# A change to a kernel

A Trainium2 kernel in raw Bass. Each change is traced through the code before it is run; then its result is given, and at the end why.

## The inputs

From the reference program:

~~~python
kernel_name = 'mk_flamingo_gated_d4_seqx_r8_f28f54'
~~~

The reference program's inputs, by name, type and shape:

~~~text
x: float32 [8, 256, 128]
ctx_768: float32 [8, 256, 96]
mask_BxS_bk0: bool [8, 256]
mask_BxS2_bf1: bool [8, 256]
mask_BxS2_bk0: bool [8, 256]
g_xattn: float32 [4]
g_ffn: float32 [4]
L0_xattn_Wq: float32 [128, 128]
L0_xattn_Wkv: float32 [256, 96]
L0_ffn_w_gate: float32 [512, 128]
L0_ffn_w_up: float32 [512, 128]
L0_ffn_w_down: float32 [128, 512]
L1_xattn_g_norm: float32 [128]
L1_xattn_Wq: float32 [128, 512]
L1_xattn_Wkv: float32 [96, 1024]
L1_xattn_null_kv: float32 [2, 64]
L1_xattn_q_scale: float32 [64]
L1_xattn_k_scale: float32 [64]
L1_xattn_Wo: float32 [512, 128]
L1_xattn_g_out: float32 [128]
L1_ffn_norm1_w: float32 [128]
L1_ffn_norm2_w: float32 [128]
L1_ffn_Wq: float32 [128, 128]
L1_ffn_Wdkv: float32 [64, 128]
L1_ffn_Wuk: float32 [128, 64]
L1_ffn_Wuv: float32 [128, 64]
L1_ffn_Wo: float32 [128, 128]
L1_ffn_ln_g: float32 [64]
L1_ffn_ln_b: float32 [64]
L1_ffn_gate_w: float32 [4, 128]
L1_ffn_gate_b: float32 [4]
L1_ffn_W1: float32 [4, 512, 128]
L1_ffn_b1: float32 [4, 512]
L1_ffn_W2: float32 [4, 128, 512]
L1_ffn_b2: float32 [4, 128]
L2_xattn_Wq: float32 [128, 128]
L2_xattn_bq: float32 [128]
L2_xattn_Wkv: float32 [256, 96]
L2_xattn_bkv: float32 [256]
L2_xattn_Wo: float32 [128, 128]
L2_xattn_bo: float32 [128]
L2_ffn_gate_w: float32 [16, 128]
L2_ffn_w_gate: float32 [16, 128, 64]
L2_ffn_w_up: float32 [16, 128, 64]
L2_ffn_w_down: float32 [16, 64, 128]
L2_ffn_sw_gate: float32 [128, 64]
L2_ffn_sw_up: float32 [128, 64]
L2_ffn_sw_down: float32 [64, 128]
L3_xattn_ln_x_g: float32 [96]
L3_xattn_ln_x_b: float32 [96]
L3_xattn_ln_l_g: float32 [128]
L3_xattn_ln_l_b: float32 [128]
L3_xattn_qn_g: float32 [64]
L3_xattn_kn_g: float32 [64]
L3_xattn_Wq: float32 [128, 128]
L3_xattn_Wkv: float32 [256, 96]
L3_xattn_Wlkv: float32 [256, 128]
L3_xattn_Wo: float32 [128, 128]
L3_xattn_bo: float32 [128]
L3_ffn_gate_w: float32 [8, 128]
L3_ffn_w1: float32 [8, 128, 256]
L3_ffn_w2: float32 [8, 256, 128]
L3_ffn_w3: float32 [8, 128, 256]
~~~

## The kernel

This version passes the check below. Parts that the changes do not touch are left out, as marked.

~~~python
from collections import namedtuple
from contextlib import ExitStack
import concourse.bass as bass
from concourse import mybir
F32 = mybir.dt.float32
BF16 = mybir.dt.bfloat16
U8 = mybir.dt.uint8
U32 = mybir.dt.uint32
ALU = mybir.AluOpType
ACT = mybir.ActivationFunctionType
AX_X = mybir.AxisListType.X
P = 128
B, S, D = 8, 256, 128
# ... lines 14 to 17 left out
SMAX0, ST0, OUT0, MISC = 0, 2, 4, 6
# ... lines 19 to 21 left out
    def after(self, b, k=None):
# ... lines 23 to 107 left out
def ln_signals(K, turned=True):
    names = dict(stats="ln_stats_ready", rstd="ln_rstd_ready", xn="xn_ready")
    if turned:
        names.update(xnT_ps="xnT_in_psum", xnT="xnT_ready")
    return {k: K.rising(name, 1) for k, name in names.items()}
LN_STEPS = 2 * T
def dve_layernorm(K, dve, chain, s, b, u, dst=None):
# ... lines 115 to 127 left out
def dve_ln_rows(K, dve, chain, s, b, u, dst=None):
# ... lines 129 to 136 left out
def pool_rstd(K, pool, s, b, u, mask=None):
# ... lines 138 to 156 left out
def act_xn_transposed(K, act, s, b, u, bank, scale=1.0):
# ... lines 158 to 194 left out
        self.K, self.name, self.sem = K, name, K.sem(name)
# ... lines 196 to 236 left out
def skewed_tiles(K, ctx, name, values=3, probs=2 * HG, wide=2 * S, given={}, misc=MISC):
# ... lines 238 to 252 left out
    h["oT"] = sb("outT", [P, G, S])
    h["rec"] = sb("inverse_sums", [P, 2, H])
    h["o"] = sb("attention_out", [P, 2, T * D])
    return h
def skewed_signals(K, projected, biased):
    s = ln_signals(K)
    s.update({k: K.rising("signal_" + k, n) for k, n in dict(ks=1, qs=1, v=1, ke_high=1, qe_high=1, ke=1, qe=1, kT_ps=1, kT=1, qT_ps=1, qT=1, smax_ps=H,
              smax=H, qm=1, qmT_ps=1, qmT=1, st_ps=H, p=H, ob=2, o=2).items()})
    s["kv_ps"], s["q_ps"] = K.rising("signal_kv_ps", 1), K.rising("signal_q_ps", 1)
    s["mixed"], s["oT"] = K.rising("signal_mix", G), K.rising("signal_oT", 2)
    if projected:
        s.update({k: K.rising("signal_" + k, 1) for k in ("woT_ps", "woT", "wo_ps")})
        s["rows_out"] = K.rising("signal_out_banks", 1)
    if biased:
        s["x"] = K.rising("signal_y", 1)
    return s
def pool_clear_expanded(K, pool, h, steps):
    nc = K.nc
    nc.gpsimd.memset(h["qe"][:, :, :, 24:E], 0.0)
    nc.gpsimd.memset(h["ke"][:, :, :, 27:E], 0.0)
    nc.gpsimd.memset(h["ke"][:, :, :, 24:27], 1.0).then_inc(steps.sem, 1)
    pool.wait_ge(steps.sem, steps.next())
def dve_clear_values(K, dve, h, cleared):
    nc = K.nc
    for i in range(h["ve"].shape[1]):
        nc.vector.memset(h["ve"][:, i, :, DH + 1:E], 0.0)
        last = nc.vector.memset(h["ve"][:, i, :, DH:DH + 1], 1.0)
    last.then_inc(cleared.sem, 1)
def pool_split(K, pool, s, h, b, rows, dst, places, low):
    nc, u = K.nc, b % 2
    src = h[rows][:, u].rearrange("p (h e) -> p h e", e=DH)
    parts = parts_of(h, dst, u)
    pool.wait_ge(s[rows].sem, s[rows].after(b))
    nc.gpsimd.tensor_copy(parts[:, :, places], src.unsqueeze(2).broadcast_to([P, T * H, 2, DH])).then_inc(s[dst + "_high"].sem, 1)
    pool.wait_ge(s[dst + "_high"].sem, s[dst + "_high"].after(b))
    nc.gpsimd.tensor_tensor(parts[:, :, low], src, parts[:, :, 0], ALU.subtract).then_inc(s[dst].sem, 1)
def pool_split_k(K, pool, s, h, b):
    pool_split(K, pool, s, h, b, "ks", "ke", slice(0, 3, 2), 1)
def pool_split_q(K, pool, s, h, b):
    if b >= 2:
        pool.wait_ge(s["qmT_ps"].sem, s["qmT_ps"].after(b - 2))
        K.nc.gpsimd.memset(h["qe"][:, b % 2, :, 24:27], 0.0)
    pool_split(K, pool, s, h, b, "qs", "qe", slice(0, 2), 2)
def pool_place_max(K, pool, steps, s, h, b):
    nc, u = K.nc, b % 2
    qe = h["qe"][:, u].rearrange("p (t h) e -> p t h e", t=T)
    pool.wait_ge(s["smax"].sem, s["smax"].after(b))
    nc.gpsimd.tensor_copy(qe[:, :, :, 24], h["nm"][:, u]).then_inc(steps.sem, 1)
    pool.wait_ge(steps.sem, steps.next())
    nc.gpsimd.tensor_tensor(h["nr"][:], h["nm"][:, u], qe[:, :, :, 24], ALU.subtract).then_inc(steps.sem, 1)
    pool.wait_ge(steps.sem, steps.next())
    nc.gpsimd.tensor_copy(qe[:, :, :, 25], h["nr"][:]).then_inc(steps.sem, 1)
    pool.wait_ge(steps.sem, steps.next())
    nc.gpsimd.tensor_tensor(qe[:, :, :, 26], h["nr"][:], qe[:, :, :, 25], ALU.subtract).then_inc(s["qm"].sem, 1)
def pe_turn_k(K, pe, s, h, b):
    pe.wait_ge(s["v"].sem, s["v"].after(b))
    pe.wait_ge(s["ke"].sem, s["ke"].after(b))
    pe_turn_heads(K, pe, h["ke"], b % 2, h["misc"]).then_inc(s["kT_ps"].sem, 1)
def pe_turn_q(K, pe, s, h, b):
    pe.wait_ge(s["qe"].sem, s["qe"].after(b))
    pe_turn_heads(K, pe, h["qe"], b % 2, MISC + 1).then_inc(s["qT_ps"].sem, 1)
def pe_turn_q_and_max(K, pe, s, h, b):
    pe.wait_ge(s["qT"].sem, s["qT"].after(min(b + 1, B - 1)))
    pe.wait_ge(s["qm"].sem, s["qm"].after(b))
    pe_turn_heads(K, pe, h["qe"], b % 2, MISC + 1).then_inc(s["qmT_ps"].sem, 1)
def act_take_kT(K, act, s, h, b):
    act.wait_ge(s["kT_ps"].sem, s["kT_ps"].after(b))
    K.nc.scalar.activation(h["kT"][:, b % 3].rearrange("p g n -> p (g n)"), K.PS[:, h["misc"], :].bitcast(BF16), ACT.Copy).then_inc(s["kT"].sem, 1)
def dve_take_qT(K, dve, s, h, b, bank=MISC + 1):
    dve.wait_ge(s["qT_ps"].sem, s["qT_ps"].after(b))
    K.nc.vector.tensor_copy(h["qT"][:, b % 3].rearrange("p g n -> p (g n)"), K.PS[:, bank, :].bitcast(BF16)).then_inc(s["qT"].sem, 1)
def dve_take_qmT(K, dve, s, h, b):
    dve.wait_ge(s["qmT_ps"].sem, s["qmT_ps"].after(b))
    K.nc.vector.tensor_copy(h["qT"][:, b % 3].rearrange("p g n -> p (g n)"), K.PS[:, h["misc"] + 1, :].bitcast(BF16)).then_inc(s["qmT"].sem, 1)
def pe_hold_clock(K, bank, products):
    for _ in range(products):
        K.nc.tensor.matmul(K.PS[:, bank, :], K.identb[:], K.pick_pairs[:].rearrange("p c n -> p (c n)"), start=True, stop=True)
def pe_hold_clock_early(K, bank, products):
    ones = K.f3_constants["ones"]
    for _ in range(products):
# ... lines 333 to 338 stand in the diff
    nc = K.nc
    c, m = scored(b, n)
    if alive(c):
        if m == 0:
            pe.wait_ge(s["kT"].sem, s["kT"].after(c))
            pe.wait_ge(s["qT"].sem, s["qT"].after(c))
        if (c, m) >= (0, 2):
            pe.wait_ge(s["smax"].sem, s["smax"].after(c, m - 1))
    if alive(b):
        if n == 0:
            pe.wait_ge(s["qmT"].sem, s["qmT"].after(b))
        if (b, n) >= (0, 2):
            pe.wait_ge(s["p"].sem, s["p"].after(b, n - 1))
    for t in range(T):
        if alive(c):
            g, r = head_strip(m)
            mm = nc.tensor.matmul(K.PS[:, SMAX0 + m % 2, t * S:(t + 1) * S], h["qT"][r, c % 3, g, t * P:(t + 1) * P], h["kT"][r, c % 3, g, :],
                                  start=True, stop=True)
            if t == T - 1:
                mm.then_inc(s["smax_ps"].sem, 1)
        if alive(b):
            g, r = head_strip(n)
            mm = nc.tensor.matmul(K.PS[:, ST0 + n % 2, t * S:(t + 1) * S], h["kT"][r, b % 3, g, t * P:(t + 1) * P], h["qT"][r, b % 3, g, :],
                                  start=True, stop=True)
            if t == T - 1:
                mm.then_inc(s["st_ps"].sem, 1)
def dve_head_max(K, dve, s, h, b, n):
    dve.wait_ge(s["smax_ps"].sem, s["smax_ps"].after(b, n + 1))
    K.nc.vector.tensor_reduce(h["nm"][:, b % 2, :, n], K.PS[:, SMAX0 + n % 2, :].rearrange("p (t n) -> p t n", t=T),
                              AX_X, ALU.max, negate=True).then_inc(s["smax"].sem, 1)
def act_head_probs(K, act, s, h, b, n):
    act.wait_ge(s["st_ps"].sem, s["st_ps"].after(b, n + 1))
    if n % HG == 0 and (b, n) >= (0, 2 * HG):
        act.wait_ge(s["mixed"].sem, s["mixed"].after(b, n // HG - 1))
    K.nc.scalar.activation(h["p"][:, n % (2 * HG)], K.PS[:, ST0 + n % 2, :], ACT.Exp).then_inc(s["p"].sem, 1)
def pe_mix_group(K, pe, s, h, b, g):
    nc = K.nc
    pe.wait_ge(s["p"].sem, s["p"].after(b, HG * (g + 1)))
    if b >= 1 and g == 0:
        pe.wait_ge(s["o"].sem, s["o"].after(b - 1, 1))
    if b >= 1 and g == 2:
        pe.wait_ge(s["o"].sem, s["o"].after(b - 1))
    if g == 0:
        pe.wait_ge(s["v"].sem, s["v"].after(b))
    for kt in range(T):
        for j in range(HG):
            n = g * HG + j
            mm = nc.tensor.matmul(K.PS[E * j:E * (j + 1), OUT0 + g // 2, (g % 2) * S:(g % 2 + 1) * S], h["ve"][:, b % 3, kt * H + n, :],
                                  h["p"][:, n % (2 * HG), kt * S:(kt + 1) * S], start=kt == 0, stop=kt == T - 1)
    mm.then_inc(s["mixed"].sem, 1)
def act_take_outT(K, act, s, h, b, half):
    act.wait_ge(s["mixed"].sem, s["mixed"].after(b, 2 * half + 2))
    K.nc.scalar.activation(h["oT"][:, 2 * half:2 * half + 2, :].rearrange("p g n -> p (g n)"), K.PS[:, OUT0 + half, :], ACT.Copy) \
        .then_inc(s["oT"].sem, 1)
def pe_turn_out_half(K, pe, s, h, b, half):
    pe.wait_ge(s["oT"].sem, s["oT"].after(b, half + 1))
    for t in range(T):
        for k in range(2):
            mm = K.nc.tensor.transpose(K.PS[:, OUT0 + half, t * S + k * P:t * S + (k + 1) * P], h["oT"][:, 2 * half + k, t * P:(t + 1) * P], K.ident[:])
    mm.then_inc(s["ob"].sem, 1)
def dve_normalise_half(K, dve, steps, s, h, b, half, gate):
    nc, hs = K.nc, slice(half * H // 2, (half + 1) * H // 2)
    dve.wait_ge(s["ob"].sem, s["ob"].after(b, half + 1))
    ob = K.PS[:, OUT0 + half, :].rearrange("p (i e) -> p i e", e=E)
    nc.vector.reciprocal(h["rec"][:, half], ob[:, :, DH]).then_inc(steps.sem, 1)
    dve.wait_ge(steps.sem, steps.next())
    o = h["o"][:, b % 2].rearrange("p (t h e) -> p t h e", t=T, e=DH)[:, :, hs]
    rec = h["rec"][:, half].unsqueeze(2).broadcast_to([P, H, DH])
    if gate is None:
        nc.vector.tensor_tensor(o, ob[:, :, 0:DH], rec, ALU.mult).then_inc(s["o"].sem, 1)
    else:
        nc.vector.scalar_tensor_tensor(o, ob[:, :, 0:DH], gate, rec, ALU.mult, ALU.mult).then_inc(s["o"].sem, 1)
def pe_keep_busy(K, h, b, bank):
    kT = h["kT"][:, b % 3].rearrange("p g n -> p (g n)")
    K.nc.tensor.matmul(K.PS[:, bank, :], kT[:, 2 * S:2 * S + P], kT[:, 0:2 * S], start=True, stop=True)
def cross_attention_programs(K, ctx, name, layer, wq, wkv, loaded, mask=None, bias=None, wo=None, load_all=None, rows_done=None):
    nc = K.nc
    s = skewed_signals(K, wo is not None, wo is not None)
    scale = DH ** -0.5
    tg = K.gates[:, layer:layer + 1]
# ... lines 419 to 421 left out
    def gpsimd(pool):
        steps = Steps(K, "pool_step")
        pool_clear_expanded(K, pool, h, steps)
        if load_all is not None:
# ... lines 426 to 436 left out
        for b, n in slots(3):
            if load_all is not None and (b, n) == (-1, 0):
# ... lines 439 to 461 left out
    def vector(dve):
        inputs, more = loaded(name), loaded("more") if load_all is not None else None
        steps = Steps(K, "vector_prep_step")
        if load_all is not None:
# ... lines 466 to 470 left out
        if load_all is not None:
# ... lines 472 to 477 left out
        if load_all is not None:
            nc.vector.memset(K.ctxT[C:C + 1, :], 1.0)
        for b, n in slots(3):
            c, m = scored(b, n)
            if alive(c):
                dve_head_max(K, dve, s, h, c, m)
            if n == 0 and 1 <= b + 3 < B:
                if more is not None and b + 3 == 1:
                    dve.wait_ge(more[1], more[0])
                if rows_done is not None:
                    dve.wait_ge(rows_done.sem, rows_done.after(b + 3))
                dve_row_stats(K, dve, steps, s, b + 3)
            if n == 6 and alive(b - 1):
                dve_normalise_half(K, dve, steps, s, h, b - 1, 1, None if wo is not None else tg)
            if n == 8 and alive(b + 2):
                dve_take_qT(K, dve, s, h, b + 2)
            if n == 13 and alive(b + 1):
                dve_take_qmT(K, dve, s, h, b + 1)
            if n == 11 and alive(b - 1) and wo is not None:
                rows = K.X[:, (b - 1) * S:b * S].rearrange("p (t d) -> p t d", t=T)
                dve.wait_ge(s["wo_ps"].sem, s["wo_ps"].after(b - 1))
                dve.wait_ge(s["x"].sem, s["x"].after(b - 1))
                nc.vector.tensor_tensor(rows, K.PS[:, MISC, S:2 * S].rearrange("p (t d) -> p t d", t=T), rows, ALU.add) \
                    .then_inc(s["rows_out"].sem, 1)
            if n == 14 and alive(b):
                dve_normalise_half(K, dve, steps, s, h, b, 0, None if wo is not None else tg)
            yield
    def scalar(act):
        inputs, more = loaded(name), loaded("more") if load_all is not None else None
        if load_all is not None:
            turns = loaded("x0_turns")
            act.wait_ge(turns[1], turns[0])
            nc.scalar.activation(K.gates[:], K.g_all[:], ACT.Tanh)
        if bias is not None:
            act.wait_ge(inputs[1], inputs[0])
            nc.scalar.activation(wq[:], wq[:], ACT.Identity, scale=scale).then_inc(scaled.sem, 1)
            nc.scalar.activation(bias["q"][:], bias["q"][:], ACT.Identity, scale=scale).then_inc(scaled.sem, 1)
            nc.scalar.activation(wo[:], wo[:], ACT.Identity, scale=tg).then_inc(scaled.sem, 1)
            nc.scalar.activation(bias["o"][:], bias["o"][:], ACT.Identity, scale=tg).then_inc(scaled.sem, 1)
            yield
        for b, n in slots(3):
            if alive(b):
                act_head_probs(K, act, s, h, b, n)
            c = b + 2
            if n == 0 and alive(c):
                act.wait_ge(s["kv_ps"].sem, s["kv_ps"].after(c))
                nc.scalar.activation(h["ks"][:, c % 2].rearrange("p (t d) -> p t d", t=T),
                                     K.PS[:, MISC, :].rearrange("p (t n) -> p t n", t=T)[:, :, 0:D], ACT.Copy).then_inc(s["ks"].sem, 1)
            if n == 2 and alive(c):
                act.wait_ge(s["xnT_ps"].sem, s["xnT_ps"].after(c))
                nc.scalar.activation(K.norm["xnT"][:, c % 2, :], K.PS[:, MISC + 1, 0:S], ACT.Copy).then_inc(s["xnT"].sem, 1)
            if n == 2 and alive(b - 1):
                act_take_outT(K, act, s, h, b - 1, 1)
            if n == 5 and alive(c):
                if c >= 3:
                    act.wait_ge(s["mixed"].sem, s["mixed"].after(c - 3))
                if c == 0:
                    act.wait_ge(cleared.sem, cleared.after(0))
                nc.scalar.activation(h["ve"][:, c % 3, :, 0:DH].rearrange("p (t h) e -> p t h e", t=T),
                                     K.PS[:, MISC, :].rearrange("p (t n) -> p t n", t=T)[:, :, D:2 * D].rearrange("p t (h e) -> p t h e", e=DH),
                                     ACT.Copy).then_inc(s["v"].sem, 1)
            if n == 4 and alive(c):
                act.wait_ge(s["q_ps"].sem, s["q_ps"].after(c))
                nc.scalar.activation(h["qs"][:, c % 2], K.PS[:, MISC + 1, S:2 * S], ACT.Copy).then_inc(s["qs"].sem, 1)
            if n == 7 and alive(c):
                act_take_kT(K, act, s, h, c)
            if n == 10 and alive(b - 1) and wo is not None:
                act.wait_ge(s["woT_ps"].sem, s["woT_ps"].after(b - 1))
                nc.scalar.activation(h["oT"][:, 2], K.PS[:, MISC, 0:S], ACT.Copy).then_inc(s["woT"].sem, 1)
            if n == 10 and alive(b):
                act_take_outT(K, act, s, h, b, 0)
            yield
    def tensor(pe):
        inputs, more = loaded(name), loaded("more") if load_all is not None else None
        if rows_done is not None:
            yield
        if load_all is not None:
            pe_hold_clock_early(K, OUT0, HEAD_HOLDS[0])
        pe.wait_ge(inputs[1], inputs[0])
        if load_all is None:
            pe.wait_ge(scaled.sem, scaled.after(0))
        for b, n in slots(3):
            c = b + 2
# ... lines 561 to 568 stand in the diff
                pe_mix_group(K, pe, s, h, *group)
            if n == 0 and alive(c):
                if c >= 1:
                    pe.wait_ge(s["kT"].sem, s["kT"].after(c - 1))
                if more is not None and c == 1:
                    pe.wait_ge(more[1], more[0])
                if c >= 4 and wo is not None:
                    pe.wait_ge(s["rows_out"].sem, s["rows_out"].after(c - 4))
                for t in range(T):
                    mm = nc.tensor.matmul(K.PS[:, MISC, t * 2 * D:(t + 1) * 2 * D], K.ctxT[0:keys, c * S + t * P:c * S + (t + 1) * P], wkv[:],
                                          start=True, stop=True)
                mm.then_inc(s["kv_ps"].sem, 1)
            if n == 1 and alive(c):
                if c >= 2:
                    pe.wait_ge(s["qmT"].sem, s["qmT"].after(c - 2))
                elif c == 1:
                    pe.wait_ge(s["qT"].sem, s["qT"].after(0))
                pe.wait_ge(s["xn"].sem, s["xn"].after(c))
                for t in range(T):
                    mm = nc.tensor.transpose(K.PS[:, MISC + 1, t * P:(t + 1) * P], K.norm["xn"][:, c % 2, t], K.ident[:])
                mm.then_inc(s["xnT_ps"].sem, 1)
            if n == 4 and alive(c):
                pe.wait_ge(s["xnT"].sem, s["xnT"].after(c))
                for t in range(T):
                    mm = nc.tensor.matmul(K.PS[:, MISC + 1, S + t * D:S + (t + 1) * D], K.norm["xnT"][:, c % 2, t * P:(t + 1) * P], wq[:],
                                          start=True, stop=True)
                mm.then_inc(s["q_ps"].sem, 1)
            if n == 7 and alive(c):
                pe_turn_k(K, pe, s, h, c)
            if n == 4 and alive(b - 1):
                pe_turn_out_half(K, pe, s, h, b - 1, 1)
            if n == 8 and alive(c):
                pe_turn_q(K, pe, s, h, c)
            if n == 8 and alive(b - 1) and wo is not None:
                pe.wait_ge(s["kT"].sem, s["kT"].after(min(c, B - 1)))
                pe.wait_ge(s["o"].sem, s["o"].after(b - 1))
                for t in range(T):
                    mm = nc.tensor.transpose(K.PS[:, MISC, t * P:(t + 1) * P], h["o"][:, (b - 1) % 2, t * P:(t + 1) * P], K.ident[:])
                mm.then_inc(s["woT_ps"].sem, 1)
            if n == 12 and alive(b - 1) and wo is not None:
                pe.wait_ge(s["woT"].sem, s["woT"].after(b - 1))
                for t in range(T):
                    mm = nc.tensor.matmul(K.PS[:, MISC, S + t * D:S + (t + 1) * D], h["oT"][:, 2, t * P:(t + 1) * P], wo[:],
                                          start=True, stop=True)
                mm.then_inc(s["wo_ps"].sem, 1)
            if n == 13 and alive(b + 1):
                pe_turn_q_and_max(K, pe, s, h, b + 1)
            if n == 12 and alive(b):
                pe_turn_out_half(K, pe, s, h, b, 0)
            if wo is None and alive(b):
                last = min(c, B - 1)
                if n in (9, 12):
                    pe.wait_ge(s["kT"].sem, s["kT"].after(last))
                    pe_keep_busy(K, h, b, MISC)
            yield
    return Programs(s, gpsimd, vector, scalar, tensor)
def cross_attention_layer(K, name, layer, wq, wkv, loaded, mask=None, bias=None, wo=None, load_all=None):
    with ExitStack() as ctx:
        own = cross_attention_programs(K, ctx, name, layer, wq, wkv, loaded, mask, bias, wo, load_all)
        with K.nc.Block() as block:
            if load_all is not None:
                @block.sync
                def _(sp):
                    load_all(sp)
            @block.gpsimd
            def _(pool):
                finish(own.gpsimd(pool))
            @block.vector
            def _(dve):
                finish(own.vector(dve))
            @block.scalar
            def _(act):
                finish(own.scalar(act))
            @block.tensor
            def _(pe):
                finish(own.tensor(pe))
F0 = 512
F0C = F0 // P
def quantised_ffn_layer(K, W, loaded, clear):
    nc = K.nc
# ... lines 649 to 653 left out
    with ExitStack() as ctx:
# ... lines 655 to 667 left out
        with nc.Block() as block:
# ... lines 669 to 672 left out
            def _(dve):
# ... lines 674 to 702 left out
                def rows_out(b):
                    dve.wait_ge(s["down_ps"].sem, s["down_ps"].after(b))
                    dve.wait_ge(s["back"].sem, s["back"].after(b))
                    for t in range(T):
                        x = K.X[:, b * S + t * P:b * S + (t + 1) * P]
                        nc.vector.scalar_tensor_tensor(x, K.PS[:, OUT0 + b % 2, t * D:(t + 1) * D], dd[:, b % 3, t:t + 1], x, ALU.mult, ALU.add)
# ... lines 709 to 793 left out
            def _(pe):
# ... lines 795 to 815 left out
                def down(b):
                    pe.wait_ge(s["hqT"].sem, s["hqT"].after(b))
                    for t in range(T):
                        for c in range(F0C):
                            mm = nc.tensor.matmul(K.PS[:, OUT0 + b % 2, t * D:(t + 1) * D], hqT[:, t, c], wq[:, 2, c * D:(c + 1) * D],
# ... lines 821 to 880 left out
def normed_attention_programs(K, ctx, W, loaded, work):
# ... lines 882 to 925 left out
    def vector(dve):
# ... lines 927 to 950 left out
        def normalise(b, half):
            u, hs = b % 2, slice(4 * half, 4 * half + 4)
            ps = K.PS[:, OUT0:OUT0 + T, 0:4 * V1].rearrange("p t (h e) -> p t h e", e=V1)
# ... lines 954 to 1122 left out
    def scalar(act):
# ... lines 1124 to 1138 left out
        for b, n in halves(3, 4):
            c, m = behind(b, n, PROBS_AT)
            if alive(c):
# ... lines 1142 to 1145 left out
                nc.scalar.activation(p[:, m % 4], K.PS[:, ST0 + m % 2, :], ACT.Exp).then_inc(s["p"].sem, 1)
# ... lines 1147 to 1189 left out
    def tensor(pe):
# ... lines 1191 to 1222 left out
        def score_pair_T(b, c):
# ... lines 1224 to 1228 left out
            for kt in range(T):
                for j in range(2):
                    nc.tensor.matmul(K.PS[:, ST0 + j, kt * S:(kt + 1) * S], kT[strip(j), b % 3, c, kt * P:(kt + 1) * P], qT[strip(j), b % 3, c, :],
                                     start=True, stop=False)
                for j in range(2):
                    mm = nc.tensor.matmul(K.PS[:, ST0 + j, kt * S:(kt + 1) * S], K.pick_pairs[strip(j), c, :], mT[strip(j), b % 2], start=False, stop=True)
            mm.then_inc(s["st_ps"].sem, 1)
        def mix_pair(b, c):
# ... lines 1237 to 1243 left out
            for j in range(2):
                at = (2 * (c % 2) + j) * V1
                for t in range(T):
                    for kt in range(T):
                        mm = nc.tensor.matmul(K.PS[:, OUT0 + t, at:at + V1], p[:, (2 * c + j) % 4, kt * S + t * P:kt * S + (t + 1) * P],
# ... lines 1249 to 1255 left out
        for b, n in halves(3, 4):
            if (b + 3) * H1 + n < HELD1:
                pe_hold_clock(K, ST0, 2)
# ... lines 1259 to 1352 left out
def latent_attention_programs(K, ctx, W, loaded, rows_done, given, aux_free, top_free):
# ... lines 1354 to 1450 left out
    def vector(dve):
# ... lines 1452 to 1500 left out
        for b, n in slots(4):
# ... lines 1502 to 1513 left out
            if n == 0 and alive(b - 2):
                y1 = K.Y[:, (b - 2) * S:(b - 1) * S]
                dve.wait_ge(s["wo_ps"].sem, s["wo_ps"].after(b - 2))
                nc.vector.tensor_tensor(y1, K.PS[:, OUT0 + 1, S:2 * S], y1, ALU.add).then_inc(s["rows_out"].sem, 1)
# ... lines 1518 to 1537 left out
    def scalar(act):
# ... lines 1539 to 1546 left out
        for b, n in slots(4):
            if alive(b):
# ... lines 1549 to 1551 left out
                nc.scalar.activation(h["p"][:, (b * H + n) % PROBS], K.PS[:, ST0 + n % 2, 0:WIDE], ACT.Exp).then_inc(s["p"].sem, 1)
# ... lines 1553 to 1584 left out
            if n == 12 and alive(b - 1):
                act.wait_ge(s["woT_ps"].sem, s["woT_ps"].after(b - 1))
                nc.scalar.activation(h["oT"][:, 2], K.PS[:, OUT0 + 1, 0:S], ACT.Copy).then_inc(s["woT"].sem, 1)
# ... lines 1588 to 1590 left out
    def tensor(pe):
# ... lines 1592 to 1596 left out
        def score_pair(b, n):
# ... lines 1598 to 1611 left out
            if alive(b):
                nc.tensor.matmul(K.PS[:, ST0 + n % 2, :].rearrange("p (t n) -> p t n", t=T)[:, :, 0:P], hidden[:],
                                 K.identb[:].unsqueeze(1).broadcast_to([P, T, P]), start=True, stop=False, skip_group_check=True)
            for t in range(T):
# ... lines 1616 to 1621 left out
                if alive(b):
                    g, r = head_strip(n)
                    mm = nc.tensor.matmul(K.PS[:, ST0 + n % 2, t * S:t * S + (T - t) * P], h["kT"][r, b % 3, g, t * P:(t + 1) * P],
# ... lines 1625 to 1627 left out
        def mix_group(b, g):
# ... lines 1629 to 1635 left out
            for kt in range(T):
                for j in range(HG):
                    n = g * HG + j
                    mm = nc.tensor.matmul(K.PS[E * j:E * (j + 1), OUT0 + g // 2, (g % 2) * S + kt * P:(g % 2 + 1) * S],
# ... lines 1640 to 1642 left out
        for b, n in slots(4):
# ... lines 1644 to 1681 left out
            if n == 11 and alive(b - 1):
                pe.wait_ge(s["o"].sem, s["o"].after(b - 1))
                for t in range(T):
                    mm = nc.tensor.transpose(K.PS[:, OUT0 + 1, t * P:(t + 1) * P], h["o"][:, (b - 1) % 2, t * P:(t + 1) * P], K.ident[:])
# ... lines 1686 to 1697 left out
            if n == 15 and alive(b - 1):
                pe.wait_ge(s["woT"].sem, s["woT"].after(b - 1))
                for t in range(T):
                    mm = nc.tensor.matmul(K.PS[:, OUT0 + 1, S + t * D:S + (t + 1) * D], h["oT"][:, 2, t * P:(t + 1) * P], W["f1_wo"][:],
# ... lines 1702 to 1795 left out
def expert_gate_programs(K, t, s, W, keys_read, queries_read, maxima_read, rows_done):
# ... lines 1797 to 1925 left out
    def tensor(pe):
# ... lines 1927 to 1964 left out
        pe_hold_clock(K, ST0, HOLD_BEFORE1)
# ... lines 1966 to 2000 left out
def expert_programs(K, t, s, W):
# ... lines 2002 to 2019 left out
    def vector(dve):
# ... lines 2021 to 2025 left out
        def biased(j):
# ... lines 2027 to 2030 left out
            nc.vector.tensor_tensor(t["out"][:, o], K.PS[:, OUT0 + j % 2, 0:T * D].rearrange("p (t d) -> p t d", t=T),
# ... lines 2032 to 2061 left out
    def tensor(pe):
# ... lines 2063 to 2081 left out
        def down(j):
# ... lines 2083 to 2086 left out
            for k in range(T):
                for c in range(CE1):
                    mm = nc.tensor.matmul(K.PS[:, OUT0 + j % 2, k * D:(k + 1) * D], hidden(j, c)[:, k * P:(k + 1) * P],
                                          weights(j)[:, HE1 + c * D:HE1 + (c + 1) * D], start=c == 0, stop=c == CE1 - 1)
            mm.then_inc(s["down"].sem, 1)
        pe_hold_clock(K, ST0, HOLD_BEFORE1)
# ... lines 2093 to 2102 left out
        pe_hold_clock(K, ST0, HOLD_AFTER1)
# ... lines 2104 to 2129 left out
def routed_ffn_programs(K, tiles, W, loaded, rows_done, maxima_read, turned_read):
# ... lines 2131 to 2136 left out
    OUT, WB, PREP = OUT0, OUT0 + 1, MISC + 1
# ... lines 2138 to 2384 left out
def perceiver_attention_programs(K, ctx, W, loaded, rows_done, prep_read, gates_read):
# ... lines 2386 to 2411 left out
    def vector(dve):
# ... lines 2413 to 2435 left out
        def normalise(b):
            mixed = K.PS[:, OUT0 + b % 2, 0:T * H3 * V3].rearrange("p (t h e) -> p t h e", t=T, h=H3)
# ... lines 2438 to 2457 left out
        for b, n in quarters(4, 5):
# ... lines 2459 to 2465 left out
            if n == 0 and alive(b - 4):
# ... lines 2467 to 2469 left out
                nc.vector.tensor_tensor(x, K.PS[:, OUT0 + (b - 4) % 2, S:2 * S], x, ALU.add).then_inc(s["out_banks"].sem, 1)
# ... lines 2471 to 2545 left out
    def scalar(act):
# ... lines 2547 to 2549 left out
        for b, n in quarters(4, 5):
            c, m = (b * U3 + n - PROBS3) // U3, (b * U3 + n - PROBS3) % U3
            if alive(c):
                bank = K.PS[:, ST0 + m % 2, :]
# ... lines 2554 to 2587 left out
            if n == 2 and alive(b - 3):
                act.wait_ge(s["oT_ps"].sem, s["oT_ps"].after(b - 3))
                nc.scalar.activation(oT[:, (b - 3) % 2], K.PS[:, OUT0 + (b - 3) % 2, 0:S], ACT.Copy).then_inc(s["oT"].sem, 1)
# ... lines 2591 to 2597 left out
    def tensor(pe):
# ... lines 2599 to 2615 left out
        def score_pair_T(b, g):
# ... lines 2617 to 2621 left out
            for k in range(2):
                kt = 2 * g + k
                for j in range(H3):
                    nc.tensor.matmul(K.PS[:, ST0 + j, k * S:(k + 1) * S], kT[strip(j), b % 3, kt * P:(kt + 1) * P], qT[strip(j), b % 3, :], start=True, stop=False)
                for j in range(H3):
                    mm = nc.tensor.matmul(K.PS[:, ST0 + j, k * S:(k + 1) * S], K.pick_pairs[strip(j), 0, :], mT[strip(j), b % 2], start=False, stop=True)
            mm.then_inc(s["st_ps"].sem, 1)
        def mix_keys(b, g):
# ... lines 2630 to 2632 left out
            for k in range(2):
                kt = 2 * g + k
                for j in range(H3):
                    for t in range(T):
                        at = (t * H3 + j) * V3
                        mm = nc.tensor.matmul(K.PS[:, OUT0 + b % 2, at:at + V3], p[:, 2 * g + j, k * S + t * P:k * S + (t + 1) * P], ve[:, b % VALUES3, kt, j, :],
# ... lines 2639 to 2646 left out
        for b, n in quarters(4, 5):
# ... lines 2648 to 2692 left out
            if n == 3 and alive(b - 3):
                pe.wait_ge(s["oT"].sem, s["oT"].after(b - 3))
                for t in range(T):
                    mm = nc.tensor.matmul(K.PS[:, OUT0 + (b - 3) % 2, S + t * D:S + (t + 1) * D], oT[:, (b - 3) % 2, t * P:(t + 1) * P], W["x3_wo"][:], start=True, stop=True)
                mm.then_inc(s["wo_ps"].sem, 1)
            if n == 1 and alive(b - 3):
                pe.wait_ge(s["o"].sem, s["o"].after(b - 3))
                for t in range(T):
                    mm = nc.tensor.transpose(K.PS[:, OUT0 + (b - 3) % 2, t * P:(t + 1) * P], o[:, (b - 3) % 2, t].rearrange("p h e -> p (h e)"), K.ident[:])
# ... lines 2702 to 2755 left out
    K.no_row = sb("row_without_home", [P, ROW3])
# ... lines 2757 to 2790 left out
def sorted_moe_programs(K, t, W, loaded, rows_done, queries_read, maxima_read):
# ... lines 2792 to 2795 left out
    s = {k: K.rising(name, dict(rows=T, placed=2).get(k, 1)) for k, name in gating.items()}
# ... lines 2797 to 2857 left out
    def vector(dve):
# ... lines 2859 to 2941 left out
        def weighted(j):
# ... lines 2943 to 2946 left out
            for k in range(T):
                ins = nc.vector.tensor_scalar(t["out"][:, o, k], K.PS[:, OUT0 + j % 2, k * D:(k + 1) * D], t["in"][:, i, k * ROW3 + D:k * ROW3 + D + 1], None, ALU.mult)
# ... lines 2949 to 3041 left out
    def tensor(pe):
# ... lines 3043 to 3096 left out
        def down(j):
# ... lines 3098 to 3101 left out
            for k in range(T):
                for c in range(CE3):
                    mm = nc.tensor.matmul(K.PS[:, OUT0 + j % 2, k * D:(k + 1) * D], t["hT"][j % 2][:, c * S + k * P:c * S + (k + 1) * P],
# ... lines 3105 to 3116 left out
def build(nc, a, out):
    with ExitStack() as ctx:
        K = Core(nc, ctx, a)
        K.X = K.sb("x_resident", [P, B * S])
        K.ident = K.sb("identity", [P, P])
        K.identb = K.sb("identity_bf16", [P, P], BF16)
        K.eps5 = K.sb("eps_1e5", [P, 2 * T])
        K.neghalf = K.sb("minus_half", [P, 4 * T])
        K.ctxT = K.sb("contextT", [C + 1, B * S])
        K.ones = K.sb("ones", [P, P])
        K.mask_u8 = K.sb("mask_queries_u8", [P, B * T], U8)
        K.mask_q = K.sb("mask_queries", [P, B * T])
        K.g_all = K.sb("gate_values", [P, 8])
        K.gates = K.sb("gate_tanh", [P, 8])
        K.mask_k1, K.mask_k1c = K.sb("mask_keys_u8", [P, B * S], U8), K.sb("mask_key_columns_u8", [P, B * T], U8)
        K.hide_rows, K.hide_cols = K.sb("hide_key_rows", [P, B * S], BF16), K.sb("hide_key_columns", [P, B * T])
        K.pick_f, K.pick_pairs = K.sb("pick_pairs_f32", [P, C1, P]), K.sb("pick_pairs", [P, C1, P], BF16)
        K.keep_cols = K.sb("keep_key_columns", [P, B * T])
        K.hide_q = K.sb("hide_later_keys", [P, T, S])
        K.PS = ctx.enter_context(nc.psum_tensor("banks", [P, 8, 512], F32))
        K.norm = norm_tiles(K)
        K.out = out
        K.f3_region = nc.dram_tensor("f3_sorted_rows", (ROWS3, ROW3), F32, kind="Internal").ap()
        K.f3_result = nc.dram_tensor("f3_returned_rows", (K3 * B * S, D), F32, kind="Internal").ap()
        K.m1_region = nc.dram_tensor("f1_sorted_rows", (ROWS1, ROW1), F32, kind="Internal").ap()
        K.m1_result = nc.dram_tensor("f1_returned_rows", (B * S, D), F32, kind="Internal").ap()
# ... lines 3143 to 3148 left out
        K.Y = K.sb("y1_resident", [P, B * S])
# ... lines 3150 to 3153 left out
        def fetch(sp, group, dst, src):
            sp.dma_start(dst, src).then_inc(K.sem("loaded_" + group), 16)
            groups[group] = groups.get(group, 0) + 16
# ... lines 3157 to 3185 left out
        def load_all(sp):
# ... lines 3187 to 3212 left out
        cross_attention_layer(K, "x0", 0, W["x0_wq"], W["x0_wkv"], loaded, mask=K.mask_q, load_all=load_all)
# ... lines 3214 to 3262 left out
        K.ctx_rows = K.sb("context_rows", [P, B * T * C])
        K.mask_k3, K.mask_k3c = K.sb("mask_ctx_u8", [P, B * S], U8), K.sb("mask_ctx_columns_u8", [P, B * T], U8)
# ... lines 3265 to 3433 left out
~~~

## The check

Each version is built for the chip and then run in the instruction-level simulator with its race detector on. The run must end, and the outputs must be finite and agree with the reference within bounds. A version can fail by a data race, a semaphore race, a deadlock, NaN or inf, wrong values, a read of memory that it has not written, or a refusal by the build. The simulator fills memory that was never written with NaN and refuses most reads of bytes that still belong to an earlier tile.

## Change 1, to the kernel above

~~~diff
--- before.py
+++ after.py
@@ -333,6 +333,8 @@
         K.nc.tensor.matmul(K.PS[:, bank, :], ones[:], ones[:].unsqueeze(1).broadcast_to([P, 4, P]), start=True, stop=True)
 HEAD_HOLDS = (4,5)
 HELD0 = {(-2, 2): 3,(-2, 4): 3,(-2, 5): 3,(-2, 6): 3,(-2, 8): 3,(-2, 9): 1,(-2, 10): 1,(-2, 11): 1,(-2, 12): 1,(-2, 13): 1,(-2, 14): 1,(-2, 15): 1,(-1, 1): 1,(-1, 3): 1,(-1, 5): 1,(-1, 7): 1,(-1, 9): 1,(-1, 11): 1,(-1, 13): 1,(-1, 15): 1}
+HELD2 = {(-2, 1): 24, (-2, 4): 2, (-2, 7): 3, (-2, 8): 3, **{(-2, n): 2 for n in range(10, 16)},
+         **{(-1, n): 1 if n in (1, 4, 7, 8, 13) else 2 for n in range(1, 16)}, **{(0, n): 1 for n in range(1, 6)}}
 def head_strip(n):
     return n // HG, slice(E * (n % HG), E * (n % HG + 1))
 def pe_score_pair(K, pe, s, h, b, n):
@@ -561,8 +563,7 @@
             if load_all is not None and (b, n) == (-2, 1):
                 pe_hold_clock_early(K, OUT0, HEAD_HOLDS[1])
                 pe.wait_ge(scaled.sem, scaled.after(0))
-            if load_all is not None:
-                pe_hold_clock_early(K, OUT0, HELD0.get((b, n), 0))
+            pe_hold_clock_early(K, OUT0, (HELD0 if load_all is not None else HELD2).get((b, n), 0))
             pe_score_pair(K, pe, s, h, b, n)
             group = mixed_at(b, n)
             if group:
~~~

### Trace

1. The diff, hunk by hunk.
 - Hunk 1 adds the dict `HELD2`: 24 products at (-2,1), small counts at later slots of b = -2, 1 or 2 at each of (-1,1..15), and 1 at (0,1..5).
 - Hunk 2 makes the slot hold in `tensor(pe)` unconditional. With `load_all` it still takes `HELD0`; otherwise it takes `HELD2`. It touches PE, reads `K.f3_constants["ones"]`, and writes PSUM bank `OUT0` = 4 across 512 fp32 columns. No semaphore changes.

2. Does the x0 layer change? There `load_all` is set, so the expression gives `HELD0.get((b, n), 0)`, as before. The surrounding `if` held no wait, so none is removed. The new holds exist only in the call with `load_all` None, the one with `bias` and `wo`.

3. Is each product legal? The operands are a [P,P] stationary tile and a [P,4,P] broadcast, which is 512 columns and 2 KiB, one bank. The x0 layer issues the same products from `ones` before any scores, so the tile has been written by then. The result goes to PSUM with `start=True, stop=True`. In this layer, any later group in that bank opens with its own `start`.

4. Can a hold destroy a sum of its own layer? `pe_mix_group` writes `OUT0 + g // 2`. Group 0 of b = 0 waits for `s["p"].after(0, 4)`, so it follows score pair 3, and (0,4) is the earliest useful slot. The body of `mixed_at` is left out. In one slot the order is hold, score pair, group. If group 0 stands at (0,5), the hold at (0,5) precedes it on PE and its `start=kt == 0` products overwrite the bank. If it stood at (0,4), the (0,5) hold would spoil it. `act_take_outT(…, 0)` at n = 10 and the turn at n = 12 fit groups at 5 and 9. No fault can be shown here.

5. Who in this layer reads bank 4 before (0,5)? `act_take_outT(b, 0)` needs alive(b) at n = 10, so (0,10) is first. `dve_normalise_half(b, 0)` is first at (0,14). Neither overlaps a hold; (0,5) is the last. The half-1 readers use bank 5.

6. Who used bank 4 before this layer? `cross_attention_programs` takes `rows_done`, and its `tensor` begins with a `yield` when that is given. So it is built to run in one block with the program that produces its rows. `cross_attention_layer` never passes `rows_done`, so another call does; that call is in left-out lines. The expert programs of the preceding layer use bank 4: `down(j)` writes `OUT0 + j % 2`, and DVE in `biased(j)` reads `K.PS[:, OUT0 + j % 2, 0:T * D]`.

7. Are the 24 products of (-2,1) ordered after the last `biased(j)` on an even j? The PE waits ahead of them are:
 - `inputs`, a weight load;
 - `scaled.sem.after(0)`, raised by ACT after scaling the weights;
 - at (-2,0) with c = 0, the kv products, where `c >= 1`, `c == 1` and `c >= 4` are all false, so no wait.
 `pe_score_pair` comes later, with nothing alive. None of these follows a DVE read of bank 4. PE queue order puts the holds after `down(j)`, but says nothing about DVE's evacuation.

8. Where does the order with the previous rows enter? `pe.wait_ge(s["xn"].sem, s["xn"].after(c))` at n = 1 depends on the row statistics, and so on `rows_done`. That wait stands after the hold in the same slot. Before the change the first bank 4 write was the mix at b = 0, well after it. At (-2,4) and later the holds follow it, and by then the returned rows imply that the expert outputs were read. Only (-2,1) is ahead of it.

9. Does the expert tail itself wait? After the last `down` it runs `pe_hold_clock(K, ST0, HOLD_AFTER1)`, on bank 2 rather than 4. The remaining PE lines are left out, so a closing wait on the DVE read cannot be confirmed. The Trainium skill's PSUM page says a TensorE write and a VectorE read in one bank and quadrant at the same time is a collision, with semaphores as the guard.

10. Deadlock: the holds wait for nothing and signal nothing, so no cycle or count changes.

11. Weighing: step 4 is only a possibility. Step 7 gives an unguarded PE write to bank 4 ahead of the one wait that would cover the expert layer's DVE read. The merged call and any tail wait are unseen, which leaves doubt. The forecast is a race on bank `OUT0`, met at the 24 products of (-2,1).

Verdict before the run: it fails with a data race (chance of passing: 39 in 100).

### Result

The version failed with a data race.

~~~text
PsumBankConflict: PSUM bank conflict (core 0): PE WRITE(banks) and the earlier DVE READ(banks) both use PSUM bank 4, partitions 0-31, and nothing orders them: the earlier instruction is DVE instruction #1502 and engine PE is only synchronized with DVE instructions through #1500.
Prior Instruction I-12422 : DVE TensorTensor wait:S[m1_tile_sent_1]>=96 out=[dt.float32@m1_tile_out_set+256:[[768, 128], [1, 256]]] in=[dt.float32@banks_set+2048:[[4096, 128], [1, 256]], dt.float32@w_f1_moe_set+3340:[[4624, 128], [0, 2], [1, 128]]] op=AluOpType.add  update:S[signal_weights]++1
Current Instruction I-15445 :  PE Matmult out=[dt.float32@banks_set+2048:[[4096, 128], [1, 512]]] in=[dt.bfloat16@f3_ones_bf16_set:[[128, 128], [0, 4], [1, 128]], dt.bfloat16@f3_ones_bf16_set:[[128, 128], [1, 128]]] start_tensor_calc=True stop_tensor_calc=True tile_size=(128, 128) tile_position=(0, 0) 
~~~

## Trying a fix

Step 7 found this fault. PE Matmult I-15445 is a `HELD2` product on bank 4. DVE TensorTensor I-12422, #1502, is a `biased(j)` read there, and PE knows DVE only through #1500. The holds ahead of the `xn` wait need a bank whose readers are already finished.

~~~diff
--- before.py
+++ after.py
@@ -564,5 +564,5 @@
                 pe_hold_clock_early(K, OUT0, HEAD_HOLDS[1])
                 pe.wait_ge(scaled.sem, scaled.after(0))
-            pe_hold_clock_early(K, OUT0, (HELD0 if load_all is not None else HELD2).get((b, n), 0))
+            pe_hold_clock_early(K, OUT0 if load_all is not None or b >= 0 else ST0, (HELD0 if load_all is not None else HELD2).get((b, n), 0))
             pe_score_pair(K, pe, s, h, b, n)
             group = mixed_at(b, n)
~~~

For b < 0 the holds now use `ST0`, bank 2, where the expert tail already runs `HOLD_AFTER1` products behind the last `down`. This layer first reads bank 2 in `act_head_probs` at b = 0, after fresh `start=True` scores and `st_ps`. The b = 0 holds stay on bank 4, behind the `xn` waits. Left-out readers of bank 2 and a first mix group possibly at (0,4) remain risks, both judged small. No count or allocation changes. Chance of passing: 82 in 100.

The patched version passed the check.

The run confirms that the patched version orders all bank 2 and bank 4 uses that the check sees; it was not run on a chip. The patch cures the fault and gives up no hold. It moves every `HELD2` hold with b < 0, though the trace places the fault only ahead of the `xn` wait; the message gives no slot, and no run tested moving (-2,1) alone. That `HOLD_AFTER1` follows the last `down` was guessed from left-out lines. Issuing the (-2,1) hold after the `xn` wait would be another way. It was not run, it rests on the same left-out lines as step 8, and the hold would no longer fill that wait.

## Why change 1 failed

The deciding rule comes from the Trainium skill's PSUM page: accesses by two engines to one bank and quadrant must be ordered by a semaphore, whatever columns they touch. Before the change, this layer's first write to bank 4 was the mix at b = 0, which the `xn` waits and the scores precede.

A chip would be exposed too. By the PSUM page, an overlap in time raises `PSUM_COLLISION` and colliding reads mostly return wrong data. How often they would overlap is not run.

The trace in hindsight. The forecast was right. Step 7 decided it, and the message bears it out, although it gives no slot.

Step 6's merged block and preceding expert layer were inferred from left-out calls; the operand `w_f1_moe_set` confirms the layer. Step 8's claim that later holds are covered, and step 9's placing of the ST0 holds "After the last `down`", also lean on left-out lines.

The result settles step 9's doubt: no tail wait covers the read. Step 4's suspicion about the (0,5) hold did not come true: the patched version keeps that hold on `OUT0` and passes the simulator.

To carry over. When filler matmuls are added to a program that starts while another layer is still draining, find the last DVE and the last ACT access, read or write, to the target PSUM bank and quadrants in that other layer. Then name a PE wait issued before the first filler that covers each of them; PE queue order does not, and here the waits for weights did not cover the DVE read.
